# A change to a kernel

A Trainium2 kernel in raw Bass. Each change is traced through the code before it is run; then its result is given, and at the end why.

## The inputs

The reference program's inputs, by name, type and shape:

~~~text
x: float32 [1, 16, 2048, 2048]
L0_conv_qw1: float32 [1, 2048, 1, 2, 16]
L0_conv_qw2: float32 [1, 2048, 1, 2, 16]
L0_conv_kw1: float32 [1, 2048, 1, 2, 16]
L0_conv_kw2: float32 [1, 2048, 1, 2, 16]
L0_conv_qdd: float32 [1, 2048, 1, 16]
L0_conv_kdd: float32 [1, 2048, 1, 16]
L0_conv_w: float32 [1, 16, 16]
L1_conv_qw1: float32 [1, 2048, 1, 2, 16]
L1_conv_qw2: float32 [1, 2048, 1, 2, 16]
L1_conv_kw1: float32 [1, 2048, 1, 2, 16]
L1_conv_kw2: float32 [1, 2048, 1, 2, 16]
L1_conv_qdd: float32 [1, 2048, 1, 16]
L1_conv_kdd: float32 [1, 2048, 1, 16]
L1_conv_w: float32 [1, 16, 16]
L2_conv_w: float32 [1, 16, 16]
L2_conv_qw1: float32 [1, 2048, 1, 2, 16]
L2_conv_qw2: float32 [1, 2048, 1, 2, 16]
L2_conv_kw1: float32 [1, 2048, 1, 2, 16]
L2_conv_kw2: float32 [1, 2048, 1, 2, 16]
L2_conv_qdd: float32 [1, 2048, 1, 16]
L2_conv_kdd: float32 [1, 2048, 1, 16]
L3_conv_qw1: float32 [1, 2048, 1, 2, 16]
L3_conv_qw2: float32 [1, 2048, 1, 2, 16]
L3_conv_kw1: float32 [1, 2048, 1, 2, 16]
L3_conv_kw2: float32 [1, 2048, 1, 2, 16]
L3_conv_qdd: float32 [1, 2048, 1, 16]
L3_conv_kdd: float32 [1, 2048, 1, 16]
L3_conv_w: float32 [1, 16, 16]
~~~

## The kernel

This version passes the check below.

~~~python
from contextlib import ExitStack
import concourse.bass as bass
from concourse import mybir
F32 = mybir.dt.float32
ALU = mybir.AluOpType
ACT = mybir.ActivationFunctionType
P = 128
C = 16
L = 4
RANK = 2
T = S = 2048
G8 = P // C
TC = 256
SC = P
TG = TC // G8
SG = SC // G8
CHUNKS = T // TC
PAIRS = S // SC // 2
FREE = C * TC
BANK = 512
UNITS = FREE // BANK
AG = BANK // P
BG = BANK // TC
MIX_BANKS = 4
BX_BANKS = 2
TR_BANKS = 2
STAGE = 4
DMA = 16
HALF = 16
A_UNITS = L * TG // HALF
RAW = HALF * C * RANK
COEF = HALF * (RANK + 1)
KS = 2 * RANK * C + C
POOL_C = 12
HK_OPS = RANK * (C - 1)
K2_OPS = RANK * C - POOL_C - 1
V_SLOTS = 4
B_STEPS, A_STEPS = 4, 5
class Step:
    def __init__(self, it, k, ch, pr, first=False, last=False, chunk_end=False):
        self.it, self.k, self.ch, self.pr = it, k, ch, pr
        self.first, self.last, self.chunk_end = first, last, chunk_end
        self.has_m, self.has_e = not (last and k == 4), not first
        self.m_slot, self.e_slot = k % 2, (k + 1) % 2
        self.m_layer = 0 if k in (0, 1, 4) else 2
        self.e_layer = 1 if k in (1, 2) else 3
        self.parity = k % 2
        self.tr_extra = UNITS * {0: 0, 1: 0, 2: 1, 3: 3, 4: 5}[k]
    def count(self, per_step, extra=0):
        return self.it * (4 * per_step) + (per_step * self.k + extra)
    def transposed(self, extra=0):
        return self.it * (6 * UNITS) + (self.tr_extra + extra)
    def pairs(self, per_pair, extra=0):
        return self.it * per_pair + extra
def build_program(nc, x_t, x_s, q_second, q_coef, k_second, k_coef, k_scalars, w, shapes, out):
    with ExitStack() as ctx:
        def sb(name, cols):
            return ctx.enter_context(nc.sbuf_tensor(name, [P, cols], F32))
        def sem(name):
            return ctx.enter_context(nc.semaphore(name))
        by_t = [sb(f"by_t{x}", FREE) for x in "ab"]
        by_s = [sb(f"by_s{x}", FREE) for x in "ab"]
        pixels = [sb(f"pixels{x}", FREE) for x in "ab"]
        stage = sb("stage", STAGE * BANK)
        a_table = [sb(f"a_table{l}", TG * P) for l in range(L)]
        b_table = [sb(f"b_table{j}", SG * P) for j in range(2)]
        b_second = [sb(f"b_second{j}", RAW) for j in range(2)]
        b_coef = [sb(f"b_coef{j}", COEF) for j in range(2)]
        a_second = [sb(f"a_second{j}", RAW) for j in range(2)]
        a_coef = [sb(f"a_coef{j}", COEF) for j in range(2)]
        rank_terms = sb("rank_terms", RAW)
        diag_terms = sb("diag_terms", HALF * C)
        compact = sb("compact", HALF * C)
        hk = sb("hk", 2 * RANK * TC)
        v = sb("v", V_SLOTS * TC)
        kscal = [sb(f"kscal{j}", KS) for j in range(2)]
        w_eye = sb("w_eye", L * C)
        consts = sb("consts", P + 2 * G8 + 2 * C)
        ident = consts[:, 0:P]
        same_t = consts[:, P:P + G8]
        same_s = consts[:, P + G8:P + 2 * G8]
        eye_t = consts[:, P + 2 * G8:P + 2 * G8 + C]
        eye_s = consts[:, P + 2 * G8 + C:]
        mix_psum = [ctx.enter_context(nc.psum_tensor(f"mix_psum{i}", [P, BANK], F32)) for i in range(MIX_BANKS)]
        bx_psum = [ctx.enter_context(nc.psum_tensor(f"bx_psum{i}", [P, BANK], F32)) for i in range(BX_BANKS)]
        tr_psum = [ctx.enter_context(nc.psum_tensor(f"tr_psum{i}", [P, BANK], F32)) for i in range(TR_BANKS)]
        consts_in = sem("consts_in")
        by_t_in = [sem(f"by_t_in_{x}") for x in "ab"]
        by_s_in = [sem(f"by_s_in_{x}") for x in "ab"]
        by_s_moved = [sem(f"by_s_moved_{x}") for x in "ab"]
        bx_moved = [sem(f"bx_moved{j}") for j in range(STAGE)]
        stored = [sem(f"stored_{x}") for x in "ab"]
        b_raw_in = [sem(f"b_raw_in{j}") for j in range(2)]
        a_raw_in = [sem(f"a_raw_in{j}") for j in range(2)]
        kscal_in = [sem(f"kscal_in{j}") for j in range(2)]
        transposed = sem("transposed")
        bx_ready = sem("bx_ready")
        mixed = sem("mixed")
        by_t_copied = sem("by_t_copied")
        bx_staged = sem("bx_staged")
        hk_begun = sem("hk_begun")
        scaled = sem("scaled")
        v_ready = sem("v_ready")
        hk_added = sem("hk_added")
        added = sem("added")
        k2_added = sem("k2_added")
        v_added = sem("v_added")
        e_complete = sem("e_complete")
        w_eye_ready = sem("w_eye_ready")
        a_table_step = sem("a_table_step")
        b_table_step = sem("b_table_step")
        b_built = sem("b_built")
        a_built = sem("a_built")
        block = ctx.enter_context(nc.Block())
        def channel(slot, c):
            return pixels[slot][:, c * TC:(c + 1) * TC]
        def pixel_unit(slot, u):
            return pixels[slot][:, :].rearrange("s (q g) -> s q g", g=TG)[:, :, u * AG:(u + 1) * AG]
        def hk_of(step, i):
            j = step.parity * RANK + i
            return hk[:, j * TC:(j + 1) * TC]
        def k1(step, i, c):
            j = i * C + c
            return kscal[step.parity][:, j:j + 1]
        def k2(step, i, c):
            j = (RANK + i) * C + c
            return kscal[step.parity][:, j:j + 1]
        def kdd(step, c):
            return kscal[step.parity][:, 2 * RANK * C + c:2 * RANK * C + c + 1]
        def for_all_steps(eng, body, prologue):
            prologue()
            def pair(ch, pr, chunk_end=False, last=False):
                it = eng.snap(ch * PAIRS + pr) if not (isinstance(ch, int) and isinstance(pr, int)) else ch * PAIRS + pr
                for k in (1, 2, 3, 4):
                    body(Step(it, k, ch, pr, last=last, chunk_end=chunk_end))
            with eng.Fori(0, CHUNKS - 1) as ch:
                with eng.Fori(0, PAIRS - 1) as pr:
                    pair(ch, pr)
                pair(ch, PAIRS - 1, chunk_end=True)
            with eng.Fori(0, PAIRS - 1) as pr:
                pair(CHUNKS - 1, pr)
            pair(CHUNKS - 1, PAIRS - 1, last=True)
        step0 = Step(0, 0, 0, 0, first=True)
        @block.sync
        def _(sp):
            def load_by_t(slot, it):
                nc.sync.dma_start(by_t[slot][:, :], x_t[bass.ds(it * 2 + slot, 1)].rearrange("a p f -> (a p) f")
                                  ).then_inc(by_t_in[slot], DMA)
            def load_by_s(slot, it):
                nc.sync.dma_start(by_s[slot][:, :], x_s[bass.ds(it * 2 + slot, 1)].rearrange("a p f -> (a p) f")
                                  ).then_inc(by_s_in[slot], DMA)
            def load_b_raw(parity, half_layer, slot, pr):
                j = (pr * 2 + slot) * 2 + half_layer
                src = k_second[bass.ds(j, 1)].rearrange("a s f -> (a s) f").unsqueeze(1).to_broadcast([G8, C, RAW])
                nc.sync.dma_start(b_second[parity][:, :], src).then_inc(b_raw_in[parity], DMA)
                nc.sync.dma_start(b_coef[parity][:, :], k_coef[bass.ds(j, 1)].rearrange("a p f -> (a p) f")
                                  ).then_inc(b_raw_in[parity], DMA)
            def load_kscal(parity, half_layer, slot, pr):
                j = (pr * 2 + slot) * 2 + half_layer
                nc.sync.dma_start(kscal[parity][:, :], k_scalars[bass.ds(j, 1)].rearrange("a p f -> (a p) f")
                                  ).then_inc(kscal_in[parity], DMA)
            def move_bx(st):
                m = st.m_slot
                for u in range(UNITS):
                    sp.wait_ge(bx_staged, st.count(UNITS, u + 1))
                    for h in range(BG):
                        g = u * BG + h
                        src = stage[:, (u % STAGE) * BANK + h * TC:(u % STAGE) * BANK + (h + 1) * TC]
                        dst = pixels[m][g * G8:(g + 1) * G8, :].rearrange("s (c t) -> s c t", c=C)
                        nc.sync.dma_start(dst, src).then_inc(bx_moved[u % STAGE], DMA)
            def move_by_s(st):
                e = st.e_slot
                for g in range(SG):
                    src = pixels[e][g * G8:(g + 1) * G8, :].rearrange("s (c t) -> s c t", c=C)
                    nc.sync.dma_start(by_s[e][:, g * TC:(g + 1) * TC], src).then_inc(by_s_moved[e], DMA)
            def body(st):
                k = st.k
                nxt = 0 if st.chunk_end or st.last else st.pr + 1
                raw = {1: (1, 1, st.pr), 2: (0, 0, nxt), 3: (0, 1, nxt), 4: (1, 0, nxt)}[k]
                if k == 1 or (k <= 3 and not st.last):
                    sp.wait_ge(b_built, st.count(1, 1))
                    load_b_raw(st.parity, *raw)
                if not (st.last and k == 4):
                    src = {1: (0, 1, st.pr), 2: (1, 0, st.pr), 3: (1, 1, st.pr), 4: (0, 0, nxt)}[k]
                    sp.wait_ge(hk_added, st.count(HK_OPS, 1 - HK_OPS))
                    load_kscal(1 - st.parity, *src)
                if k == 3 and not st.last:
                    sp.wait_ge(bx_ready, st.count(UNITS))
                    load_by_s(0, st.it + 1)
                if k == 4 and not st.last:
                    sp.wait_ge(bx_ready, st.count(UNITS))
                    load_by_s(1, st.it + 1)
                    sp.wait_ge(stored[0], st.pairs(DMA, DMA))
                    load_by_t(0, st.it + 1)
                if st.has_m:
                    move_bx(st)
                sp.wait_ge(e_complete, st.count(1))
                e = st.e_slot
                if st.e_layer == 1:
                    move_by_s(st)
                else:
                    nc.sync.dma_start(out[bass.ds(st.it * 2 + e, 1)].rearrange("a p f -> (a p) f"),
                                      pixels[e][:, :]).then_inc(stored[e], DMA)
                if k == 4 and not st.last:
                    load_by_t(1, st.it + 1)
                if k == 4:
                    sp.wait_ge(stored[1], st.pairs(DMA, DMA))
                    if st.last:
                        sp.wait_ge(stored[0], st.pairs(DMA, DMA))
                    else:
                        load_b_raw(st.parity, *raw)
            def prologue():
                nc.sync.dma_start(consts[:, :], shapes).then_inc(consts_in, DMA)
                nc.sync.dma_start(w_eye[:, :], w.unsqueeze(1).to_broadcast([C, G8, L * C])).then_inc(consts_in, DMA)
                load_b_raw(0, 0, 0, 0)
                load_b_raw(1, 0, 1, 0)
                load_kscal(1, 0, 0, 0)
                load_by_s(0, 0)
                load_by_t(0, 0)
                load_by_s(1, 0)
                load_by_t(1, 0)
                sp.wait_ge(b_built, 1)
                load_b_raw(0, 1, 0, 0)
                move_bx(step0)
            for_all_steps(sp, body, prologue)
        @block.tensor
        def _(pe):
            def transposes(st, slot, first_unit):
                for u in range(UNITS):
                    pe.wait_ge(by_t_copied, st.transposed(first_unit + u + 1))
                    for g in range(AG):
                        src = pixel_unit(slot, u)[:, :, g]
                        last = nc.tensor.matmul(tr_psum[u % TR_BANKS][:, g * P:(g + 1) * P], src, ident,
                                                is_transpose=True, start=True, stop=True)
                    last.then_inc(transposed, 1)
            def b_products(st):
                m = st.m_slot
                if st.m_layer == 0:
                    pe.wait_ge(by_s_in[m], (st.pairs(DMA, DMA * (2 if st.k == 4 else 1))))
                else:
                    pe.wait_ge(by_s_moved[m], st.pairs(SG * DMA, SG * DMA))
                pe.wait_ge(b_built, st.count(1, 1))
                for u in range(UNITS):
                    if not (st.first and u < BX_BANKS):
                        pe.wait_ge(bx_staged, st.count(UNITS, u + 1 - BX_BANKS))
                    for h in range(BG):
                        g = u * BG + h
                        last = nc.tensor.matmul(bx_psum[u % BX_BANKS][:, h * TC:(h + 1) * TC],
                                                b_table[st.parity][:, g * P:(g + 1) * P],
                                                by_s[m][:, g * TC:(g + 1) * TC], start=True, stop=True)
                    last.then_inc(bx_ready, 1)
            def a_products(st, slot, layer, unit0, tr_units):
                for u in range(UNITS):
                    if tr_units is not None:
                        pe.wait_ge(by_t_copied, st.transposed(tr_units + u + 1 + TR_BANKS))
                    if not (st.first and u < MIX_BANKS):
                        pe.wait_ge(added, st.count(2 * UNITS, unit0 + u + 1 - MIX_BANKS))
                    for g in range(AG):
                        j = u * AG + g
                        last = nc.tensor.matmul(mix_psum[u % MIX_BANKS][:, g * P:(g + 1) * P],
                                                by_t[slot][:, j * P:(j + 1) * P],
                                                a_table[layer][:, j * P:(j + 1) * P], start=True, stop=True)
                    last.then_inc(mixed, 1)
            def wait_a_table(st, layer, next_chunk=False):
                pe.wait_ge(a_built, st.ch * A_UNITS + (A_UNITS * next_chunk + 2 * (layer + 1)))
            def body(st):
                pe.wait_ge(added, st.count(2 * UNITS, -UNITS))
                transposes(st, st.e_slot, 0)
                if st.m_layer == 2:
                    pe.wait_ge(e_complete, st.count(1, -1))
                    transposes(st, st.m_slot, UNITS)
                if st.has_m:
                    b_products(st)
                wait_a_table(st, st.e_layer)
                a_products(st, st.e_slot, st.e_layer, -UNITS, 0)
                if st.has_m:
                    wait_a_table(st, st.m_layer, next_chunk=st.chunk_end and st.k == 4)
                    if st.m_layer == 0:
                        pe.wait_ge(by_t_in[st.m_slot], st.pairs(DMA, DMA * (2 if st.k == 4 else 1)))
                    a_products(st, st.m_slot, st.m_layer, 0, UNITS if st.m_layer == 2 else None)
            def prologue():
                pe.wait_ge(consts_in, 2 * DMA)
                b_products(step0)
                wait_a_table(step0, 0)
                pe.wait_ge(by_t_in[0], DMA)
                a_products(step0, 0, 0, 0, None)
            for_all_steps(pe, body, prologue)
        @block.scalar
        def _(act):
            def copy_transposes(st, slot, first_unit, after=None):
                for u in range(UNITS):
                    act.wait_ge(transposed, st.transposed(first_unit + u + 1))
                    nc.scalar.activation(by_t[slot][:, u * BANK:(u + 1) * BANK], tr_psum[u % TR_BANKS][:, :],
                                         ACT.Copy).then_inc(by_t_copied, 1)
                    if after:
                        after(u)
            def stage_bx(st, after=None):
                for u in range(UNITS):
                    act.wait_ge(bx_ready, st.count(UNITS, u + 1))
                    if not (st.first and u < STAGE):
                        act.wait_ge(bx_moved[u % STAGE], st.count(2 * BG * DMA, (u // STAGE) * BG * DMA))
                    nc.scalar.activation(stage[:, (u % STAGE) * BANK:(u % STAGE + 1) * BANK], bx_psum[u % BX_BANKS][:, :],
                                         ACT.Copy).then_inc(bx_staged, 1)
                    if after:
                        after(u)
            def scale_by_kdd(st, c):
                if c:
                    act.wait_ge(hk_added, st.count(HK_OPS, RANK * c - HK_OPS))
                ch = channel(st.e_slot, c)
                nc.scalar.activation(ch, ch, ACT.Copy, scale=kdd(st, c)).then_inc(scaled, 1)
            def body(st):
                act.wait_ge(kscal_in[st.parity], st.pairs(2 * DMA, DMA * {1: 1, 2: 1, 3: 2, 4: 2}[st.k]))
                act.wait_ge(added, st.count(2 * UNITS, -UNITS))
                for i in range(RANK):
                    nc.scalar.activation(hk_of(st, i), channel(st.e_slot, 0), ACT.Copy,
                                         scale=k1(st, i, 0)).then_inc(hk_begun, 1)
                copy_transposes(st, st.e_slot, 0)
                pending = list(range(C))
                def some(n):
                    def run(u):
                        for _ in range(n):
                            if pending:
                                scale_by_kdd(st, pending.pop(0))
                    return run
                if st.m_layer == 2:
                    copy_transposes(st, st.m_slot, UNITS, some(1))
                if st.has_m:
                    stage_bx(st, some(1 if st.m_layer == 2 else 2))
                some(C)(0)
                for c in range(POOL_C):
                    if c == 0:
                        act.wait_ge(hk_added, st.count(HK_OPS))
                    act.wait_ge(v_added, st.count(POOL_C, c + 1 - POOL_C))
                    j = c % V_SLOTS
                    nc.scalar.activation(v[:, j * TC:(j + 1) * TC], hk_of(st, 1), ACT.Copy,
                                         scale=k2(st, 1, c)).then_inc(v_ready, 1)
            def prologue():
                act.sem_inc(by_t_copied, TR_BANKS)
                stage_bx(step0)
            for_all_steps(act, body, prologue)
        @block.vector
        def _(dve):
            def add_mixed(st, slot, unit0, u):
                dve.wait_ge(mixed, st.count(2 * UNITS, unit0 + u + 1))
                dst = pixel_unit(slot, u)
                src = mix_psum[u % MIX_BANKS][:, :].rearrange("s (g q) -> s q g", g=AG)
                nc.vector.tensor_tensor(dst, src, dst, ALU.add).then_inc(added, 1)
            def bx_in_pixels(st):
                for j in range(STAGE):
                    dve.wait_ge(bx_moved[j], st.count(2 * BG * DMA, 2 * BG * DMA))
            def body(st):
                e = st.e_slot
                dve.wait_ge(kscal_in[st.parity], st.pairs(2 * DMA, DMA * {1: 1, 2: 1, 3: 2, 4: 2}[st.k]))
                dve.wait_ge(added, st.count(2 * UNITS, -UNITS))
                for c in range(1, C):
                    for i in range(RANK):
                        j = RANK * (c - 1) + i
                        if c == 1:
                            dve.wait_ge(hk_begun, st.count(RANK, i + 1 - RANK))
                        else:
                            dve.wait_ge(hk_added, st.count(HK_OPS, j - 1 - HK_OPS))
                        nc.vector.scalar_tensor_tensor(out=hk_of(st, i), in0=channel(e, c), scalar=k1(st, i, c),
                                                       in1=hk_of(st, i), op0=ALU.mult, op1=ALU.add
                                                       ).then_inc(hk_added, 1)
                dve.wait_ge(scaled, st.count(C))
                for u in range(UNITS):
                    add_mixed(st, e, -UNITS, u)
                terms = [(c, 0) for c in range(C)] + [(c, 1) for c in range(POOL_C, C)]
                units = list(range(UNITS)) if st.has_m else []
                dve.wait_ge(hk_added, st.count(HK_OPS))
                dve.wait_ge(added, st.count(2 * UNITS))
                for n, (c, i) in enumerate(terms[:-1]):
                    if i == 1:
                        dve.wait_ge(k2_added, st.count(K2_OPS, c + 1 - K2_OPS))
                    nc.vector.scalar_tensor_tensor(out=channel(e, c), in0=hk_of(st, i), scalar=k2(st, i, c),
                                                   in1=channel(e, c), op0=ALU.mult, op1=ALU.add
                                                   ).then_inc(k2_added, 1)
                    if n % 2 and n >= 3 and units:
                        if units[0] == 0:
                            bx_in_pixels(st)
                        add_mixed(st, st.m_slot, 0, units.pop(0))
                for u in units:
                    add_mixed(st, st.m_slot, 0, u)
                dve.wait_ge(k2_added, st.count(K2_OPS))
                dve.wait_ge(v_added, st.count(POOL_C, V_SLOTS))
                c, i = terms[-1]
                nc.vector.scalar_tensor_tensor(out=channel(e, c), in0=hk_of(st, i), scalar=k2(st, i, c),
                                               in1=channel(e, c), op0=ALU.mult, op1=ALU.add).then_inc(e_complete, 1)
            def prologue():
                bx_in_pixels(step0)
                for u in range(UNITS):
                    add_mixed(step0, 0, 0, u)
            for_all_steps(dve, body, prologue)
        @block.gpsimd
        def _(pool):
            def build_compact(second, coef, eye, w, step, before):
                grid = compact[:, :].rearrange("p (g c) -> p g c", c=C)
                diag = diag_terms[:, :].rearrange("p (g c) -> p g c", c=C)
                terms = rank_terms[:, :].rearrange("p (g i c) -> p g i c", i=RANK, c=C)
                nc.gpsimd.tensor_tensor(
                    rank_terms[:, :].rearrange("p (g c) -> p g c", c=C),
                    second[:, :].rearrange("p (g c) -> p g c", c=C),
                    coef[:, 0:HALF * RANK].unsqueeze(2).to_broadcast([P, HALF * RANK, C]), ALU.mult).then_inc(step, 1)
                pool.wait_ge(step, before + 1)
                nc.gpsimd.tensor_tensor(grid, terms[:, :, 0, :], terms[:, :, 1, :], ALU.add).then_inc(step, 1)
                nc.gpsimd.tensor_tensor(
                    diag, eye.unsqueeze(1).to_broadcast([P, HALF, C]),
                    coef[:, HALF * RANK:].unsqueeze(2).to_broadcast([P, HALF, C]), ALU.mult).then_inc(step, 1)
                pool.wait_ge(step, before + 3)
                nc.gpsimd.tensor_tensor(grid, grid, diag, ALU.add).then_inc(step, 1)
                pool.wait_ge(step, before + 4)
                if w is not None:
                    nc.gpsimd.tensor_tensor(grid, grid, w.unsqueeze(1).to_broadcast([P, HALF, C]),
                                            ALU.add).then_inc(step, 1)
                    pool.wait_ge(step, before + 5)
                return grid
            def build_b_table(parity, before):
                grid = build_compact(b_second[parity], b_coef[parity], eye_s, None, b_table_step, before)
                nc.gpsimd.tensor_tensor(
                    b_table[parity][:, :].rearrange("p (g s c) -> p g s c", s=G8, c=C),
                    grid.unsqueeze(2).to_broadcast([P, HALF, G8, C]),
                    same_s.unsqueeze(1).unsqueeze(3).to_broadcast([P, HALF, G8, C]), ALU.mult).then_inc(b_built, 1)
            def build_a_half(layer, half, before):
                build_compact(a_second[half], a_coef[half], eye_t, w_eye[:, layer * C:(layer + 1) * C],
                              a_table_step, before)
                nc.gpsimd.tensor_tensor(
                    a_table[layer][:, half * HALF * P:(half + 1) * HALF * P].rearrange("p (g t) -> p g t", t=G8),
                    compact[:, :].unsqueeze(2).to_broadcast([P, HALF * C, G8]),
                    same_t.unsqueeze(1).to_broadcast([P, HALF * C, G8]), ALU.mult).then_inc(a_built, 1)
            def build_b(st):
                par = 1 - st.parity
                loads = {0: 1, 1: 2, 2: 2, 3: 3, 4: 3}[st.k]
                pool.wait_ge(b_raw_in[par], st.pairs(2 * 2 * DMA, loads * 2 * DMA))
                pool.wait_ge(b_built, st.count(1, 1))
                halves = {1: 0, 2: 0, 3: 2, 4: 4}[st.k] if st.chunk_end else 0
                if st.first:
                    pool.wait_ge(a_built, 2)
                else:
                    pool.wait_ge(a_built, st.ch * A_UNITS + (A_UNITS + halves))
                    pool.wait_ge(bx_ready, st.count(UNITS))
                build_b_table(par, st.count(B_STEPS, B_STEPS))
            def load_a_raw(ch, layer, half):
                j = (ch * L + layer) * 2 + half
                src = q_second[bass.ds(j, 1)].to_broadcast([C, G8, RAW])
                nc.gpsimd.dma_start(a_second[half][:, :], src).then_inc(a_raw_in[half], DMA)
                nc.gpsimd.dma_start(a_coef[half][:, :], q_coef[bass.ds(j, 1)].rearrange("a p f -> (a p) f")
                                    ).then_inc(a_raw_in[half], DMA)
            def build_a(ch, layer, b_tables, free=None):
                for half in range(2):
                    if not (isinstance(ch, int) and ch == 0 and layer == 0):
                        pool.wait_ge(a_built, ch * A_UNITS + (2 * layer + half - 1))
                    load_a_raw(ch, layer, half)
                pool.wait_ge(b_built, b_tables)
                if free is not None:
                    pool.wait_ge(*free)
                for half in range(2):
                    pool.wait_ge(a_raw_in[half], ch * (L * 2 * DMA) + (layer + 1) * 2 * DMA)
                    if half or layer or not (isinstance(ch, int) and ch == 0):
                        pool.wait_ge(a_built, ch * A_UNITS + (2 * layer + half))
                    build_a_half(layer, half, ch * (A_UNITS * A_STEPS) + (2 * layer + half) * A_STEPS)
            def add_v(st):
                for c in range(POOL_C):
                    pool.wait_ge(v_ready, st.count(POOL_C, c + 1 - POOL_C))
                    pool.wait_ge(k2_added, st.count(K2_OPS, c + 1 - K2_OPS))
                    ch = channel(st.e_slot, c)
                    j = c % V_SLOTS
                    term = nc.gpsimd.tensor_tensor(ch, ch, v[:, j * TC:(j + 1) * TC], ALU.add)
                    term.then_inc(v_added, 1)
            def body(st):
                if not (st.last and st.k >= 3):
                    build_b(st)
                add_v(st)
                if st.chunk_end and st.k >= 2:
                    layer = st.k - 2
                    build_a(st.ch + 1, layer, st.count(1, 2), (mixed, st.count(2 * UNITS, -UNITS)))
                    if layer == 2:
                        build_a(st.ch + 1, 3, st.count(1, 2), (mixed, st.count(2 * UNITS)))
            def prologue():
                pool.sem_inc(v_added, V_SLOTS)
                pool.wait_ge(consts_in, 2 * DMA)
                w_rows = w_eye[:, :].rearrange("p (l c) -> p l c", c=C)
                nc.gpsimd.tensor_tensor(w_rows, w_rows, eye_t.unsqueeze(1).to_broadcast([P, L, C]),
                                        ALU.add).then_inc(w_eye_ready, 1)
                pool.wait_ge(b_raw_in[0], 2 * DMA)
                build_b_table(0, 0)
                pool.wait_ge(w_eye_ready, 1)
                build_a(0, 0, 1)
                build_b(step0)
                for layer in (1, 2, 3):
                    build_a(0, layer, 2)
            for_all_steps(pool, body, prologue)
MATMUL_LAYERS, ELEMENT_LAYERS = (0, 2), (1, 3)
def kernel(**inputs):
    import numpy as np
    import concourse.bacc as bacc
    from concourse.bass_utils import run_bass_kernel_spmd
    def per_layer(name):
        return [np.asarray(inputs[f"L{l}_conv_{name}"]) for l in range(L)]
    stiles, halves = S // SC, TG // HALF
    x = np.asarray(inputs["x"]).reshape(C, T, S)
    x_t = x.reshape(C, CHUNKS, G8, TG, stiles, SC).transpose(1, 4, 0, 2, 3, 5).reshape(-1, P, FREE)
    x_s = x.reshape(C, CHUNKS, TC, stiles, SG, G8).transpose(1, 3, 5, 0, 4, 2).reshape(-1, P, FREE)
    q1 = np.stack([a.reshape(CHUNKS, G8, halves, HALF, RANK, C) for a in per_layer("qw1")], 1)
    q2 = np.stack([a.reshape(CHUNKS, G8, halves, HALF, RANK, C) for a in per_layer("qw2")], 1)
    qd = np.stack([a.reshape(CHUNKS, G8, halves, HALF, C) for a in per_layer("qdd")], 1)
    q_second = q2.transpose(0, 1, 3, 2, 4, 5, 6).reshape(-1, G8, RAW)
    q_coef = np.concatenate([q1.transpose(0, 1, 3, 6, 2, 4, 5).reshape(-1, P, HALF * RANK),
                             qd.transpose(0, 1, 3, 5, 2, 4).reshape(-1, P, HALF)], 2)
    k1, k2, kd = per_layer("kw1"), per_layer("kw2"), per_layer("kdd")
    m1 = np.stack([k1[l].reshape(stiles, SG, G8, RANK, C) for l in MATMUL_LAYERS], 1)
    m2 = np.stack([k2[l].reshape(stiles, SG, G8, RANK, C) for l in MATMUL_LAYERS], 1)
    md = np.stack([kd[l].reshape(stiles, SG, G8, C) for l in MATMUL_LAYERS], 1)
    k_second = m2.transpose(0, 1, 3, 2, 4, 5).reshape(-1, G8, RAW)
    k_coef = np.concatenate([m1.transpose(0, 1, 3, 5, 2, 4).reshape(-1, P, SG * RANK),
                             md.transpose(0, 1, 3, 4, 2).reshape(-1, P, SG)], 2)
    k_scalars = np.stack([np.concatenate([k1[l].reshape(stiles, SC, RANK * C), k2[l].reshape(stiles, SC, RANK * C),
                                          kd[l].reshape(stiles, SC, C)], 2) for l in ELEMENT_LAYERS], 1)
    k_scalars = k_scalars.reshape(-1, P, KS)
    w = np.stack([a.reshape(C, C) for a in per_layer("w")], 1).reshape(C, L * C)
    p = np.arange(P)[:, None]
    shapes = np.concatenate([p == np.arange(P), p % G8 == np.arange(G8), p // C == np.arange(G8),
                             p // G8 == np.arange(C), p % C == np.arange(C)], 1).astype(np.float32)
    nc = bacc.Bacc("TRN2", target_bir_lowering=False, num_devices=1)
    arrays, args = {}, []
    for name, a in (("x_t", x_t), ("x_s", x_s), ("q_second", q_second), ("q_coef", q_coef), ("k_second", k_second),
                    ("k_coef", k_coef), ("k_scalars", k_scalars), ("w", w), ("shapes", shapes)):
        arrays[name] = np.ascontiguousarray(a)
        args.append(nc.dram_tensor(name, a.shape, F32, kind="ExternalInput").ap())
    args.append(nc.dram_tensor("out", (CHUNKS * stiles, P, FREE), F32, kind="ExternalOutput").ap())
    build_program(nc, *args)
    result = run_bass_kernel_spmd(nc, [arrays], core_ids=[0]).results[0]["out"]
    return result.reshape(CHUNKS, stiles, SC, C, TC).transpose(3, 0, 4, 1, 2).reshape(1, C, T, S)
~~~

## The check

Each version is built for the chip and then run in the instruction-level simulator with its race detector on. The run must end, and the outputs must be finite and agree with the reference within bounds. A version can fail by a data race, a semaphore race, a deadlock, NaN or inf, wrong values, a read of memory that it has not written, or a refusal by the build. The simulator fills memory that was never written with NaN and refuses most reads of bytes that still belong to an earlier tile.

## Change 1, to the kernel above

~~~diff
--- before.py
+++ after.py
@@ -24,6 +24,7 @@
 MIX_BANKS = 4
 BX_BANKS = 2
 TR_BANKS = 2
+TR_LAG = 3
 STAGE = 4
 DMA = 16
 HALF = 16
@@ -32,8 +33,10 @@
 COEF = HALF * (RANK + 1)
 KS = 2 * RANK * C + C
 POOL_C = 12
-HK_OPS = RANK * (C - 1)
+HK_OPS = RANK * C
 K2_OPS = RANK * C - POOL_C - 1
+EARLY, FM0, FM2, EVERY, SC0, SC2, SCB, SCB2, BM0, BM2, BFIRST, AHEAD, AE0, AE2, PS0, PS1 = 0, 6, 8, 2, 2, 2, 1, 1, 8, 8, 0, 5, 3, 3, 6, 14
+POOL_SCALED = range(PS0, PS1)
 V_SLOTS = 4
 B_STEPS, A_STEPS = 4, 5
 class Step:
@@ -45,7 +48,8 @@
         self.m_layer = 0 if k in (0, 1, 4) else 2
         self.e_layer = 1 if k in (1, 2) else 3
         self.parity = k % 2
-        self.tr_extra = UNITS * {0: 0, 1: 0, 2: 1, 3: 3, 4: 5}[k]
+        self.tr_extra = UNITS * {0: 0, 1: 1, 2: 2, 3: 4, 4: 6}[k]
+        self.tr_new = UNITS if self.m_layer == 2 else 0
     def count(self, per_step, extra=0):
         return self.it * (4 * per_step) + (per_step * self.k + extra)
     def transposed(self, extra=0):
@@ -87,7 +91,7 @@
         consts_in = sem("consts_in")
         by_t_in = [sem(f"by_t_in_{x}") for x in "ab"]
         by_s_in = [sem(f"by_s_in_{x}") for x in "ab"]
-        by_s_moved = [sem(f"by_s_moved_{x}") for x in "ab"]
+        by_s_moved = [[sem(f"by_s_moved_{x}{u}") for u in range(UNITS)] for x in "ab"]
         bx_moved = [sem(f"bx_moved{j}") for j in range(STAGE)]
         stored = [sem(f"stored_{x}") for x in "ab"]
         b_raw_in = [sem(f"b_raw_in{j}") for j in range(2)]
@@ -98,8 +102,8 @@
         mixed = sem("mixed")
         by_t_copied = sem("by_t_copied")
         bx_staged = sem("bx_staged")
-        hk_begun = sem("hk_begun")
         scaled = sem("scaled")
+        pool_scaled = sem("pool_scaled")
         v_ready = sem("v_ready")
         hk_added = sem("hk_added")
         added = sem("added")
@@ -172,41 +176,45 @@
                 e = st.e_slot
                 for g in range(SG):
                     src = pixels[e][g * G8:(g + 1) * G8, :].rearrange("s (c t) -> s c t", c=C)
-                    nc.sync.dma_start(by_s[e][:, g * TC:(g + 1) * TC], src).then_inc(by_s_moved[e], DMA)
+                    nc.sync.dma_start(by_s[e][:, g * TC:(g + 1) * TC], src).then_inc(by_s_moved[e][g // BG], DMA)
             def body(st):
                 k = st.k
                 nxt = 0 if st.chunk_end or st.last else st.pr + 1
                 raw = {1: (1, 1, st.pr), 2: (0, 0, nxt), 3: (0, 1, nxt), 4: (1, 0, nxt)}[k]
-                if k == 1 or (k <= 3 and not st.last):
+                if k == 1:
+                    move_bx(st)
                     sp.wait_ge(b_built, st.count(1, 1))
                     load_b_raw(st.parity, *raw)
-                if not (st.last and k == 4):
-                    src = {1: (0, 1, st.pr), 2: (1, 0, st.pr), 3: (1, 1, st.pr), 4: (0, 0, nxt)}[k]
+                elif k <= 3:
+                    sp.wait_ge(transposed, st.transposed(UNITS))
+                    load_b_raw(st.parity, *raw)
+                src = {1: (0, 1, st.pr), 2: (1, 0, st.pr), 3: (1, 1, st.pr), 4: (0, 0, nxt)}[k]
+                if k < 4:
                     sp.wait_ge(hk_added, st.count(HK_OPS, 1 - HK_OPS))
                     load_kscal(1 - st.parity, *src)
-                if k == 3 and not st.last:
+                elif not st.last:
+                    sp.wait_ge(stored[0], st.pairs(DMA, DMA))
+                    load_kscal(1 - st.parity, *src)
+                if st.has_m and k != 1:
+                    move_bx(st)
+                if k >= 3 and not st.last:
+                    e = st.e_slot
                     sp.wait_ge(bx_ready, st.count(UNITS))
-                    load_by_s(0, st.it + 1)
-                if k == 4 and not st.last:
-                    sp.wait_ge(bx_ready, st.count(UNITS))
-                    load_by_s(1, st.it + 1)
-                    sp.wait_ge(stored[0], st.pairs(DMA, DMA))
-                    load_by_t(0, st.it + 1)
-                if st.has_m:
-                    move_bx(st)
+                    load_by_s(e, st.it + 1)
+                    sp.wait_ge(mixed, st.count(2 * UNITS))
+                    load_by_t(e, st.it + 1)
                 sp.wait_ge(e_complete, st.count(1))
-                e = st.e_slot
                 if st.e_layer == 1:
                     move_by_s(st)
                 else:
-                    nc.sync.dma_start(out[bass.ds(st.it * 2 + e, 1)].rearrange("a p f -> (a p) f"),
-                                      pixels[e][:, :]).then_inc(stored[e], DMA)
-                if k == 4 and not st.last:
-                    load_by_t(1, st.it + 1)
+                    nc.sync.dma_start(out[bass.ds(st.it * 2 + st.e_slot, 1)].rearrange("a p f -> (a p) f"),
+                                      pixels[st.e_slot][:, :]).then_inc(stored[st.e_slot], DMA)
                 if k == 4:
                     sp.wait_ge(stored[1], st.pairs(DMA, DMA))
                     if st.last:
                         sp.wait_ge(stored[0], st.pairs(DMA, DMA))
+                        for j in range(2):
+                            sp.wait_ge(b_raw_in[j], st.pairs(2 * 2 * DMA, 3 * 2 * DMA))
                     else:
                         load_b_raw(st.parity, *raw)
             def prologue():
@@ -225,22 +233,23 @@
             for_all_steps(sp, body, prologue)
         @block.tensor
         def _(pe):
-            def transposes(st, slot, first_unit):
-                for u in range(UNITS):
-                    pe.wait_ge(by_t_copied, st.transposed(first_unit + u + 1))
-                    for g in range(AG):
-                        src = pixel_unit(slot, u)[:, :, g]
-                        last = nc.tensor.matmul(tr_psum[u % TR_BANKS][:, g * P:(g + 1) * P], src, ident,
-                                                is_transpose=True, start=True, stop=True)
-                    last.then_inc(transposed, 1)
-            def b_products(st):
-                m = st.m_slot
-                if st.m_layer == 0:
+            def transpose_unit(st, slot, first_unit, u):
+                pe.wait_ge(by_t_copied, st.transposed(first_unit + u + 1))
+                for g in range(AG):
+                    src = pixel_unit(slot, u)[:, :, g]
+                    last = nc.tensor.matmul(tr_psum[u % TR_BANKS][:, g * P:(g + 1) * P], src, ident,
+                                            is_transpose=True, start=True, stop=True)
+                last.then_inc(transposed, 1)
+            def b_products(st, before=None, between=None):
+                m, m_layer_2 = st.m_slot, st.m_layer == 2
+                if not m_layer_2:
                     pe.wait_ge(by_s_in[m], (st.pairs(DMA, DMA * (2 if st.k == 4 else 1))))
-                else:
-                    pe.wait_ge(by_s_moved[m], st.pairs(SG * DMA, SG * DMA))
                 pe.wait_ge(b_built, st.count(1, 1))
                 for u in range(UNITS):
+                    if before:
+                        before(u)
+                    if m_layer_2:
+                        pe.wait_ge(by_s_moved[m][u], st.pairs(BG * DMA, BG * DMA))
                     if not (st.first and u < BX_BANKS):
                         pe.wait_ge(bx_staged, st.count(UNITS, u + 1 - BX_BANKS))
                     for h in range(BG):
@@ -249,94 +258,115 @@
                                                 b_table[st.parity][:, g * P:(g + 1) * P],
                                                 by_s[m][:, g * TC:(g + 1) * TC], start=True, stop=True)
                     last.then_inc(bx_ready, 1)
-            def a_products(st, slot, layer, unit0, tr_units):
-                for u in range(UNITS):
-                    if tr_units is not None:
-                        pe.wait_ge(by_t_copied, st.transposed(tr_units + u + 1 + TR_BANKS))
-                    if not (st.first and u < MIX_BANKS):
-                        pe.wait_ge(added, st.count(2 * UNITS, unit0 + u + 1 - MIX_BANKS))
-                    for g in range(AG):
-                        j = u * AG + g
-                        last = nc.tensor.matmul(mix_psum[u % MIX_BANKS][:, g * P:(g + 1) * P],
-                                                by_t[slot][:, j * P:(j + 1) * P],
-                                                a_table[layer][:, j * P:(j + 1) * P], start=True, stop=True)
-                    last.then_inc(mixed, 1)
+                    if between:
+                        between(u)
+            def a_product_unit(st, slot, layer, unit0, tr_unit, u):
+                if tr_unit is not None:
+                    pe.wait_ge(by_t_copied, st.transposed(tr_unit + u + 1 + TR_BANKS))
+                if not (st.first and u < MIX_BANKS):
+                    pe.wait_ge(added, st.count(2 * UNITS, unit0 + u + 1 - MIX_BANKS))
+                for g in range(AG):
+                    j = u * AG + g
+                    last = nc.tensor.matmul(mix_psum[u % MIX_BANKS][:, g * P:(g + 1) * P],
+                                            by_t[slot][:, j * P:(j + 1) * P],
+                                            a_table[layer][:, j * P:(j + 1) * P], start=True, stop=True)
+                last.then_inc(mixed, 1)
             def wait_a_table(st, layer, next_chunk=False):
                 pe.wait_ge(a_built, st.ch * A_UNITS + (A_UNITS * next_chunk + 2 * (layer + 1)))
+            def m_products(st, tr_unit):
+                for u in range(UNITS + TR_LAG):
+                    if u < UNITS:
+                        a_product_unit(st, st.m_slot, st.m_layer, 0, tr_unit, u)
+                    if u >= TR_LAG:
+                        pe.wait_ge(added, st.count(2 * UNITS, u - TR_LAG + 1))
+                        transpose_unit(st, st.m_slot, st.tr_new, u - TR_LAG)
             def body(st):
-                pe.wait_ge(added, st.count(2 * UNITS, -UNITS))
-                transposes(st, st.e_slot, 0)
+                def e_products(units):
+                    for u in units:
+                        a_product_unit(st, st.e_slot, st.e_layer, -UNITS, -UNITS, u)
+                rest = list(range(UNITS))
+                def some_e_products(count):
+                    if count and len(rest) == UNITS:
+                        wait_a_table(st, st.e_layer)
+                    e_products([rest.pop(0) for _ in range(min(count, len(rest)))])
                 if st.m_layer == 2:
                     pe.wait_ge(e_complete, st.count(1, -1))
-                    transposes(st, st.m_slot, UNITS)
+                    for u in range(AHEAD):
+                        transpose_unit(st, st.m_slot, 0, u)
+                def transposes(u):
+                    if u + AHEAD < UNITS:
+                        transpose_unit(st, st.m_slot, 0, u + AHEAD)
                 if st.has_m:
-                    b_products(st)
-                wait_a_table(st, st.e_layer)
-                a_products(st, st.e_slot, st.e_layer, -UNITS, 0)
+                    b_products(st, transposes if st.m_layer == 2 else None,
+                               lambda u: some_e_products(MIX_BANKS if u == (AE2 if st.m_layer == 2 else AE0) else
+                                                         1 if u >= (BM2 if st.m_layer == 2 else BM0) else 0))
+                some_e_products(UNITS)
                 if st.has_m:
                     wait_a_table(st, st.m_layer, next_chunk=st.chunk_end and st.k == 4)
                     if st.m_layer == 0:
                         pe.wait_ge(by_t_in[st.m_slot], st.pairs(DMA, DMA * (2 if st.k == 4 else 1)))
-                    a_products(st, st.m_slot, st.m_layer, 0, UNITS if st.m_layer == 2 else None)
+                    m_products(st, 0 if st.m_layer == 2 else None)
             def prologue():
                 pe.wait_ge(consts_in, 2 * DMA)
                 b_products(step0)
                 wait_a_table(step0, 0)
                 pe.wait_ge(by_t_in[0], DMA)
-                a_products(step0, 0, 0, 0, None)
+                m_products(step0, None)
             for_all_steps(pe, body, prologue)
         @block.scalar
         def _(act):
-            def copy_transposes(st, slot, first_unit, after=None):
-                for u in range(UNITS):
-                    act.wait_ge(transposed, st.transposed(first_unit + u + 1))
-                    nc.scalar.activation(by_t[slot][:, u * BANK:(u + 1) * BANK], tr_psum[u % TR_BANKS][:, :],
-                                         ACT.Copy).then_inc(by_t_copied, 1)
-                    if after:
-                        after(u)
-            def stage_bx(st, after=None):
-                for u in range(UNITS):
-                    act.wait_ge(bx_ready, st.count(UNITS, u + 1))
-                    if not (st.first and u < STAGE):
-                        act.wait_ge(bx_moved[u % STAGE], st.count(2 * BG * DMA, (u // STAGE) * BG * DMA))
-                    nc.scalar.activation(stage[:, (u % STAGE) * BANK:(u % STAGE + 1) * BANK], bx_psum[u % BX_BANKS][:, :],
-                                         ACT.Copy).then_inc(bx_staged, 1)
-                    if after:
-                        after(u)
+            def copy_transpose(st, slot, first_unit, u):
+                act.wait_ge(transposed, st.transposed(first_unit + u + 1))
+                nc.scalar.activation(by_t[slot][:, u * BANK:(u + 1) * BANK], tr_psum[u % TR_BANKS][:, :],
+                                     ACT.Copy).then_inc(by_t_copied, 1)
+            def stage_bx(st, u):
+                act.wait_ge(bx_ready, st.count(UNITS, u + 1))
+                if not (st.first and u < STAGE):
+                    act.wait_ge(bx_moved[u % STAGE], st.count(2 * BG * DMA, (u // STAGE) * BG * DMA))
+                nc.scalar.activation(stage[:, (u % STAGE) * BANK:(u % STAGE + 1) * BANK], bx_psum[u % BX_BANKS][:, :],
+                                     ACT.Copy).then_inc(bx_staged, 1)
             def scale_by_kdd(st, c):
-                if c:
-                    act.wait_ge(hk_added, st.count(HK_OPS, RANK * c - HK_OPS))
+                act.wait_ge(hk_added, st.count(HK_OPS, RANK * (c + 1) - HK_OPS))
                 ch = channel(st.e_slot, c)
                 nc.scalar.activation(ch, ch, ACT.Copy, scale=kdd(st, c)).then_inc(scaled, 1)
             def body(st):
                 act.wait_ge(kscal_in[st.parity], st.pairs(2 * DMA, DMA * {1: 1, 2: 1, 3: 2, 4: 2}[st.k]))
-                act.wait_ge(added, st.count(2 * UNITS, -UNITS))
-                for i in range(RANK):
-                    nc.scalar.activation(hk_of(st, i), channel(st.e_slot, 0), ACT.Copy,
-                                         scale=k1(st, i, 0)).then_inc(hk_begun, 1)
-                copy_transposes(st, st.e_slot, 0)
-                pending = list(range(C))
-                def some(n):
-                    def run(u):
-                        for _ in range(n):
-                            if pending:
-                                scale_by_kdd(st, pending.pop(0))
-                    return run
+                channels = [c for c in range(C) if c not in POOL_SCALED]
+                def scale_some(count):
+                    for _ in range(min(count, len(channels))):
+                        scale_by_kdd(st, channels.pop(0))
+                scale_some(SC2 if st.m_layer == 2 else SC0)
                 if st.m_layer == 2:
-                    copy_transposes(st, st.m_slot, UNITS, some(1))
+                    for u in range(AHEAD):
+                        copy_transpose(st, st.m_slot, 0, u)
+                        scale_some(1)
                 if st.has_m:
-                    stage_bx(st, some(1 if st.m_layer == 2 else 2))
-                some(C)(0)
-                for c in range(POOL_C):
-                    if c == 0:
-                        act.wait_ge(hk_added, st.count(HK_OPS))
-                    act.wait_ge(v_added, st.count(POOL_C, c + 1 - POOL_C))
-                    j = c % V_SLOTS
-                    nc.scalar.activation(v[:, j * TC:(j + 1) * TC], hk_of(st, 1), ACT.Copy,
-                                         scale=k2(st, 1, c)).then_inc(v_ready, 1)
+                    for u in range(UNITS):
+                        if st.m_layer == 2 and u + AHEAD < UNITS:
+                            copy_transpose(st, st.m_slot, 0, u + AHEAD)
+                        stage_bx(st, u)
+                        scale_some(SCB if st.m_layer == 0 else SCB2)
+                scale_some(C)
+                products = list(range(POOL_C))
+                def multiply_some(count):
+                    for _ in range(min(count, len(products))):
+                        c = products.pop(0)
+                        if c == 0:
+                            act.wait_ge(hk_added, st.count(HK_OPS))
+                        act.wait_ge(v_added, st.count(POOL_C, c + 1 - POOL_C))
+                        j = c % V_SLOTS
+                        nc.scalar.activation(v[:, j * TC:(j + 1) * TC], hk_of(st, 1), ACT.Copy,
+                                             scale=k2(st, 1, c)).then_inc(v_ready, 1)
+                multiply_some(POOL_C)
+                if st.has_m:
+                    for u in range(UNITS):
+                        copy_transpose(st, st.m_slot, st.tr_new, u)
             def prologue():
                 act.sem_inc(by_t_copied, TR_BANKS)
-                stage_bx(step0)
+                for u in range(UNITS):
+                    stage_bx(step0, u)
+                for u in range(UNITS):
+                    copy_transpose(step0, 0, 0, u)
             for_all_steps(act, body, prologue)
         @block.vector
         def _(dve):
@@ -352,40 +382,43 @@
                 e = st.e_slot
                 dve.wait_ge(kscal_in[st.parity], st.pairs(2 * DMA, DMA * {1: 1, 2: 1, 3: 2, 4: 2}[st.k]))
                 dve.wait_ge(added, st.count(2 * UNITS, -UNITS))
+                for i in range(RANK):
+                    nc.vector.tensor_scalar(out=hk_of(st, i), in0=channel(e, 0), scalar1=k1(st, i, 0), scalar2=None,
+                                            op0=ALU.mult).then_inc(hk_added, 1)
                 for c in range(1, C):
                     for i in range(RANK):
-                        j = RANK * (c - 1) + i
-                        if c == 1:
-                            dve.wait_ge(hk_begun, st.count(RANK, i + 1 - RANK))
-                        else:
-                            dve.wait_ge(hk_added, st.count(HK_OPS, j - 1 - HK_OPS))
+                        dve.wait_ge(hk_added, st.count(HK_OPS, RANK * (c - 1) + i + 1 - HK_OPS))
                         nc.vector.scalar_tensor_tensor(out=hk_of(st, i), in0=channel(e, c), scalar=k1(st, i, c),
                                                        in1=hk_of(st, i), op0=ALU.mult, op1=ALU.add
                                                        ).then_inc(hk_added, 1)
-                dve.wait_ge(scaled, st.count(C))
+                dve.wait_ge(scaled, st.count(C - len(POOL_SCALED)))
+                dve.wait_ge(pool_scaled, st.count(len(POOL_SCALED)))
                 for u in range(UNITS):
                     add_mixed(st, e, -UNITS, u)
-                terms = [(c, 0) for c in range(C)] + [(c, 1) for c in range(POOL_C, C)]
-                units = list(range(UNITS)) if st.has_m else []
                 dve.wait_ge(hk_added, st.count(HK_OPS))
                 dve.wait_ge(added, st.count(2 * UNITS))
-                for n, (c, i) in enumerate(terms[:-1]):
-                    if i == 1:
-                        dve.wait_ge(k2_added, st.count(K2_OPS, c + 1 - K2_OPS))
-                    nc.vector.scalar_tensor_tensor(out=channel(e, c), in0=hk_of(st, i), scalar=k2(st, i, c),
-                                                   in1=channel(e, c), op0=ALU.mult, op1=ALU.add
-                                                   ).then_inc(k2_added, 1)
-                    if n % 2 and n >= 3 and units:
-                        if units[0] == 0:
-                            bx_in_pixels(st)
+                def add_term(c, i):
+                    return nc.vector.scalar_tensor_tensor(out=channel(e, c), in0=hk_of(st, i), scalar=k2(st, i, c),
+                                                          in1=channel(e, c), op0=ALU.mult, op1=ALU.add)
+                units = list(range(UNITS)) if st.has_m else []
+                def add_mixed_some(count):
+                    if units and len(units) == UNITS:
+                        bx_in_pixels(st)
+                    for _ in range(min(count, len(units))):
                         add_mixed(st, st.m_slot, 0, units.pop(0))
-                for u in units:
-                    add_mixed(st, st.m_slot, 0, u)
+                for c in range(C):
+                    add_term(c, 0).then_inc(k2_added, 1)
+                    first = FM2 if st.m_layer == 2 else FM0
+                    if c >= first and (c - first) % EVERY == 0:
+                        add_mixed_some(1)
+                for c in range(POOL_C, C - 1):
+                    dve.wait_ge(k2_added, st.count(K2_OPS, c + 1 - K2_OPS))
+                    add_term(c, 1).then_inc(k2_added, 1)
+                    add_mixed_some(EARLY)
                 dve.wait_ge(k2_added, st.count(K2_OPS))
                 dve.wait_ge(v_added, st.count(POOL_C, V_SLOTS))
-                c, i = terms[-1]
-                nc.vector.scalar_tensor_tensor(out=channel(e, c), in0=hk_of(st, i), scalar=k2(st, i, c),
-                                               in1=channel(e, c), op0=ALU.mult, op1=ALU.add).then_inc(e_complete, 1)
+                add_term(C - 1, 1).then_inc(e_complete, 1)
+                add_mixed_some(UNITS)
             def prologue():
                 bx_in_pixels(step0)
                 for u in range(UNITS):
@@ -467,9 +500,16 @@
                     term = nc.gpsimd.tensor_tensor(ch, ch, v[:, j * TC:(j + 1) * TC], ALU.add)
                     term.then_inc(v_added, 1)
             def body(st):
-                if not (st.last and st.k >= 3):
+                pool.wait_ge(kscal_in[st.parity], st.pairs(2 * DMA, DMA * {1: 1, 2: 1, 3: 2, 4: 2}[st.k]))
+                for c in POOL_SCALED:
+                    pool.wait_ge(hk_added, st.count(HK_OPS, RANK * (c + 1) - HK_OPS))
+                    ch = channel(st.e_slot, c)
+                    nc.gpsimd.tensor_tensor(ch, ch, kdd(st, c).to_broadcast([P, TC]), ALU.mult).then_inc(pool_scaled, 1)
+                if not (st.last and st.k >= 3) and BFIRST:
                     build_b(st)
                 add_v(st)
+                if not (st.last and st.k >= 3) and not BFIRST:
+                    build_b(st)
                 if st.chunk_end and st.k >= 2:
                     layer = st.k - 2
                     build_a(st.ch + 1, layer, st.count(1, 2), (mixed, st.count(2 * UNITS, -UNITS)))
~~~

### Trace

1. Hunks in order.
- Constants: `HK_OPS` becomes 32, `TR_LAG = 3`, and `POOL_SCALED` covers channels 6 to 13.
- `tr_extra` is renumbered and `tr_new` is added.
- `by_s_moved` is split per unit. `hk_begun` is removed and `pool_scaled` is added.
- sync: `move_bx` moves, the b_raw wait becomes `transposed` at k=2,3, and the loads of kscal, by_s and by_t move.
- tensor: the transposes of the next e slot move into `m_products` of the step before, and the products interleave.
- scalar: the copies of those transposes come at the end of the step. Scaling covers 8 channels.
- vector: hk channel 0 uses `tensor_scalar`. The m adds are rescheduled, some after `e_complete`.
- gpsimd: scales 8 channels in `pixels[e]`, then `add_v`, then `build_b`.

2. Do the transposed counts agree? Step 0 makes transposes 1 to 8 and k=1 makes 9 to 16. k=2 makes 17 to 24 (old m), then 25 to 32 (new). k=3 makes 33 to 48 and k=4 makes 49 to 56. With 48 per iteration, the next k=1 starts at 48+8. The e products wait `transposed(-UNITS + u + 1 + TR_BANKS)`; at k=2 that is 16-8+u+3, or u+1 copies of k=1's group plus the initial 2. The counts agree.

3. Does the b_raw load at k=2 overwrite `b_second[0]` before it is consumed? The load waits for transposed 24. With AHEAD=5, units 5 to 7 are transposed inside `b_products`, after `pe.wait_ge(b_built, st.count(1, 1))`, which is 3. That is the build which read it. At k=4 `bx_ready` gives the same proof in non-last steps. Closing totals: parity 0 gets 64+64it+32, parity 1 gets 32+64it+64, and both equal the wait of 64it+96.

4. `move_bx` against the split `by_s_moved`: does bx unit 0, sent back at k=2, overwrite pixels still being read? Unit 0 needs `by_s_moved[m][0]`, covering g=0,1. The write goes to partitions of g=0,1 only, which those DMAs have already read. The PE reads all partitions for the first transposes, but `sp.wait_ge(transposed, st.transposed(UNITS))` precedes `move_bx`. At k=1 `stored[1]`, and at k=4 `stored[0]`, were awaited. No hole here.

5. Does anything deadlock? In `m_products` the order is a0..a3,T0,a4,T1,a5,T2,a6,T3,a7,T4,T5,T6,T7. T2 needs one copy, and ACT copies only after its 12 v products. Those need `v_added`, hence `k2_added` up to 12. On DVE, layer 0 adds units at c=6,8,10,12,14, five in all. a0..a4 precede T2, so they are available. T0 and T1 need added 1 and 2 and the two free banks. DVE reaches `e_complete` and then adds the remaining units. At k=2, T7 needs six copies, and ACT copies T5 before `stage_bx(0)`. `stage_bx(4)` needs `move_bx`, reached after hk_added's first op and transposed 24. `build_b` after `add_v` of step k serves step k+1 only. The waits make progress.

6. by_t reuse: the copy of new unit u overwrites `by_t[m]` unit u after the a product of that unit, which the PE completes first, since matmuls complete in program order. `load_by_t(e)` waits for mixed 16k, when the e products are finished. The by_s loads wait for bx_ready 8k, after slot e was last multiplied.

7. kscal reuse: the load after the first hk op of step k follows DVE's waits of step k-1 on `pool_scaled` and on `v_added` 12(k-1)+4, so Pool and ACT reads are done. At k=4, `stored[0]` implies `e_complete` of k=3. Pool's new wait has the same counts as ACT's.

8. hk: `tensor_scalar` writes channel 0 twice (increments 1 and 2), and c=1 waits for 1 and 2. At c=15 the last wait is 30 or 31, with total 32 per step. Its operands are SBUF fp32 with a [P,1] scalar, which is legal. Pool's `kdd(...).to_broadcast([P, TC])` is an SBUF operand in `tensor_tensor`, also legal.

9. Who still reads `pixels[e]` when it is scaled? The readers are DVE hk ops and now the PE transposes T0..T7 issued in the previous step's `m_products`. `pixel_unit(slot, u)` takes four of every 32 columns, so every unit touches all 16 channels. ACT's scaling follows its own eight `copy_transpose` calls, each behind `transposed`, so ACT is ordered. DVE's e adds follow `scaled`, so they are ordered too.

10. Is Pool ordered? Its waits before writing channel 6 are `kscal_in[st.parity]` and `hk_added` at 14 ops into the step. Trace at k=1, it=0, slot 0. DVE's chain is `added` ≥ 8, kscal_in, then 14 hk ops. None waits on `transposed` or `by_t_copied`. `added` 8 means mixed 8, and a7 was issued after T3, so only T0..T3 are finished. T4..T7 follow a7; T7 starts only after added 8 and also needs ACT's copy of T5. kscal for k=1 was loaded in the prologue. Pool's prologue waits on consts, b_raw, a_raw and the build semaphores, none of which follows T7.

11. Could another path close it at later steps? For k=3, sp loads kscal after transposed 24, but the needed group is 25 to 32. For k=4 it is after 40, with 41 to 48 needed. For k=2 the load waits only on hk_added of k=1. For the next k=1 it is behind `stored[0]`. Pool's `build_b` waits for bx_ready of the previous step's b products, which precede `m_products`. `build_a` waits on mixed, at most the e products. Nothing orders T7 before Pool's write. In the former code all scaling was on ACT after its copies, and this link went with the move to Pool.

12. Timing: 14 DVE operations normally give T4..T7 time to finish, so values would likely be right. The read by PE and the write by Pool on channels 6 to 13 remain without a semaphore path, and engines are unsynchronized otherwise. The other moves hold. The forecast is a data race on `pixels[e]`, first at step 1, with some chance of passing if the detector only judges accesses near in time.

Verdict before the run: it fails with a data race (chance of passing: 30 in 100).

### Result

The version failed with a data race.

~~~text
RaceCondition: Single-core race (core 0)
WRITE(pixelsa) without proper synchronization with prior op READ(pixelsa) which is PE instruction #65, but this WRITE is only synchronized with PE instructions through #64.
Prior Instruction I-1349 :  PE Matmult wait:S[by_t_copied]>=5 out=[dt.float32@tr_psum0_set:[[512, 128], [1, 128]]] in=[dt.float32@consts_set:[[176, 128], [1, 128]], dt.float32@pixelsa_set+16:[[4096, 128], [32, 128]]] start_tensor_calc=True stop_tensor_calc=True is_transpose=True tile_size=(128, 128) tile_position=(0, 0) 
Current Instruction I-11248 :  PL TensorTensor wait:S[hk_added]>=R[Pool_tmp_11245] out=[dt.float32@pixelsa_set+1536:[[4096, 128], [1, 256]]] in=[dt.float32@pixelsa_set+1536:[[4096, 128], [1, 256]], dt.float32@kscal1_set+70:[[80, 128], [0, 256]]] op=AluOpType.mult  update:S[pool_scaled]++1
~~~

## Trying a fix

Steps 9 to 11 found this. The PE read, `by_t_copied` >= 5 at offset 16, is T4; the Pool write at offset 1536 is channel 6. Pool needs a wait for the whole previous-step transpose group, `st.transposed()`, before its scaling loop.

~~~diff
--- before.py
+++ after.py
@@ -502,4 +502,5 @@
             def body(st):
                 pool.wait_ge(kscal_in[st.parity], st.pairs(2 * DMA, DMA * {1: 1, 2: 1, 3: 2, 4: 2}[st.k]))
+                pool.wait_ge(transposed, st.transposed())
                 for c in POOL_SCALED:
                     pool.wait_ge(hk_added, st.count(HK_OPS, RANK * (c + 1) - HK_OPS))
~~~

The wait asks for 8, 16, 32 and 48 plus 48 per iteration, exactly the transposes issued before steps 1 to 4, so T4 to T7 finish before Pool writes. T7 needs ACT copies of the previous step, which need only `v_added` from Pool's earlier `add_v`; no cycle appears. All increments come from PE in order. The remaining risk is a fault in the other moves that this race hid. Chance of passing: 85 in 100.

The patched version passed the check.

The run confirms that the wait on `transposed` removes the race, that no deadlock follows and that the check finds no second fault; it was not run on a chip. The patch cures the fault. It forbids the overlap of Pool's scaling with T4 to T7, which is the race itself; a wait on `by_t_copied` there would serve too. The forecast's "need only `v_added`" is false: those copies also rest on `b_built`, `a_built` and, after step 0, `pool_scaled`, all of which Pool raised earlier.

## Why change 1 failed

The rule is the Trainium skill's: engines run in parallel and only semaphores order them. Before the change all kdd scaling was on ACT, behind ACT's own copies of the slot's transposes. Each copy waited for `transposed`, so the order came with the engine. The eight channels that went to Pool left that order behind.

`transposed` is raised by the matmuls themselves, and the skill's TensorE page says that matmuls complete in program order, so the group's last count covers every earlier read.

A chip could therefore transpose scaled pixels if T4 to T7 ran late. How often was not measured.

The trace in hindsight. The forecast was right. Step 10 decided it, with step 9's remark that every unit touches all 16 channels. Step 8 is false twice. "At c=15 the last wait is 30 or 31": `RANK * (c - 1) + i + 1` gives 29 and 30. "`tensor_scalar` writes channel 0 twice": it reads channel 0 and writes the two hk rows. Neither touches the finding. Step 3's "At k=4 `bx_ready` gives the same proof" is false as well: sync's own wait there asks for 8k, the products through step 3, which needed only the fourth build, while the fifth build is the one that reads `b_second[0]`. The `bx_staged` waits of `move_bx` at k=4 give the proof, so the load is still safe. The result settles step 12's doubt whether the detector judges by time: it reported the missing order. Step 5 overstates one need: "hence `k2_added` up to 12" should be 8, because `v_added` starts at `V_SLOTS` = 4 and the twelfth v product waits only for Pool's eighth add; its finding of progress stands, and the patched version ran to the end. Step 11's "waits only on hk_added of k=1" leaves out the `bx_staged` and `b_built` waits that sync passes first at k=1, but neither follows that step's new transposes. The later steps' races in step 11 were not reported by a run of their own; the one added wait covers them too, since `st.transposed()` gives 16, 32 and 48 at k=2, 3 and 4 of the first iteration.

To carry over. When an in-place update moves to another engine, list every reader that the old engine's earlier waits covered, here the PE transposes behind ACT's copies. Check that the new engine has a path of waits to every one of them.
